# A change to a kernel

A Trainium2 kernel in raw Bass. Each change is traced through the code before it is run; then its result is given, and at the end why.

## The inputs

From the reference program:

~~~python
kernel_name = 'mk_macaron_d1_jaxref_r8_63a2c7'
_drawn_inputs = setup_inputs
def setup_inputs(seed: int=0):
    np.random.seed(seed)
    _w = jnp.asarray
    def _L0_attn_setup():
        import jax, jax.numpy as jnp
        import numpy as np
        HEADS = 16
        DIM_HEAD = 64
        key = jax.random.key(seed)
        ks = jax.random.split(key, 5)
        b, n, dim = (4, 256, 128)
        return {'x': jax.random.normal(ks[0], (b, n, dim), dtype=jnp.float32), 'Wq': jax.random.normal(ks[1], (dim, HEADS * DIM_HEAD), dtype=jnp.float32) * dim ** (-0.5), 'Wkv': jax.random.normal(ks[2], (dim, DIM_HEAD), dtype=jnp.float32) * dim ** (-0.5), 'null_kv': jax.random.normal(ks[3], (DIM_HEAD,), dtype=jnp.float32), 'Wout': jax.random.normal(ks[4], (HEADS * DIM_HEAD, dim), dtype=jnp.float32) * (HEADS * DIM_HEAD) ** (-0.5)}
    _L0_attn_in = _L0_attn_setup()
    def _L0_ffn_setup():
        import jax, jax.numpy as jnp
        import numpy as np
        N_HEADS = 16
        NUM_EXPERTS = 4
        TOP_K = 2
        D_MODEL = 128
        GATE_HID = 128
        key = jax.random.key(seed)
        ks = jax.random.split(key, 12)
        B, T, C, E = (2, 128, D_MODEL, NUM_EXPERTS)
        s = 1.0 / np.sqrt(C)
        return {'hidden_states': jax.random.normal(ks[0], (B, T, C), jnp.float32), 'Wq': jax.random.normal(ks[1], (E, C, C), jnp.float32) * s, 'bq': jnp.zeros((E, C), jnp.float32), 'Wk': jax.random.normal(ks[2], (E, C, C), jnp.float32) * s, 'bk': jnp.zeros((E, C), jnp.float32), 'Wv': jax.random.normal(ks[3], (E, C, C), jnp.float32) * s, 'bv': jnp.zeros((E, C), jnp.float32), 'Wg1': jax.random.normal(ks[4], (C, GATE_HID), jnp.float32) * s, 'bg1': jnp.zeros((GATE_HID,), jnp.float32), 'Wg2': jax.random.normal(ks[5], (GATE_HID, E), jnp.float32) / np.sqrt(GATE_HID), 'bg2': jnp.zeros((E,), jnp.float32), 'Wo': jax.random.normal(ks[6], (C, C), jnp.float32) * s, 'bo': jnp.zeros((C,), jnp.float32)}
    _L0_ffn_in = _L0_ffn_setup()
    _d = {'L0_attn_x': _L0_attn_in['x'], 'L0_attn_Wq': _L0_attn_in['Wq'], 'L0_attn_Wkv': _L0_attn_in['Wkv'], 'L0_attn_null_kv': _L0_attn_in['null_kv'], 'L0_attn_Wout': _L0_attn_in['Wout'], 'L0_ffn_Wq': _L0_ffn_in['Wq'], 'L0_ffn_bq': _L0_ffn_in['bq'], 'L0_ffn_Wk': _L0_ffn_in['Wk'], 'L0_ffn_bk': _L0_ffn_in['bk'], 'L0_ffn_Wv': _L0_ffn_in['Wv'], 'L0_ffn_bv': _L0_ffn_in['bv'], 'L0_ffn_Wg1': _L0_ffn_in['Wg1'], 'L0_ffn_bg1': _L0_ffn_in['bg1'], 'L0_ffn_Wg2': _L0_ffn_in['Wg2'], 'L0_ffn_bg2': _L0_ffn_in['bg2'], 'L0_ffn_Wo': _L0_ffn_in['Wo'], 'L0_ffn_bo': _L0_ffn_in['bo']}
    _x0 = _d['L0_attn_x']
    _d['L0_attn_x'] = jax.random.normal(jax.random.fold_in(jax.random.key(seed), 1), (2, 1024, 128), dtype=_x0.dtype)
    del _x0
    return _d
def setup_inputs(seed=0):
    import zlib
    import numpy as np
    out = dict(_drawn_inputs(seed))
    spreads = {'L0_ffn_bq': (0.0, 0.8),
     'L0_ffn_bk': (0.0, 2.0),
     'L0_ffn_bv': (0.0, 0.1),
     'L0_ffn_bg1': (0.0, 2.0),
     'L0_ffn_bg2': (0.0, 0.8),
     'L0_ffn_bo': (0.0, 0.1)}
    factors = {'L0_ffn_Wg1': 8.0}
    for name, (base, spread) in spreads.items():
        noise = np.random.default_rng([zlib.crc32(name.encode()), seed]).standard_normal(out[name].shape)
        drawn = base * np.exp(spread * noise) if base else spread * noise
        out[name] = jnp.asarray(drawn.astype(out[name].dtype))
    for name, factor in factors.items():
        out[name] = (out[name] * factor).astype(out[name].dtype)
    return out
~~~

## The kernel

This version passes the check below. Parts that the changes do not touch are left out, as marked.

~~~python
from contextlib import ExitStack
import concourse.bass as bass
from concourse import mybir
F32 = mybir.dt.float32
BF16 = mybir.dt.bfloat16
ALU = mybir.AluOpType
ACT = mybir.ActivationFunctionType
AX = mybir.AxisListType.X
P = 128
C = 128
EPS = 1e-5
def build(nc, x_in, a_wq, a_wkv, a_null, a_wout, f_wq, f_bq, f_wk, f_bk, f_wv, f_bv,
          f_wg1, f_bg1, f_wg2, f_bg2, f_wo, f_bo, out):
    B, T, _ = x_in.shape
    NT = T // P
    HALF = 512
    E = f_wq.shape[0]
    FH = 16
    FD = C // FH
    F_SCALE = float(FD) ** -0.5
    UNITS = B * FH
    NB = 4
    SHIFT = 7
    AH, AD = 16, a_wkv.shape[1]
    PAIRS = AH // 2
    A_SCALE = float(AD) ** -0.5
    KEYS = T + 1
    RING = 6
    A_LAG = 3
    MASKED = -1e30
    with ExitStack() as ctx:
        def sb(name, shape, dt=F32):
            return ctx.enter_context(nc.sbuf_tensor(name, shape, dt))
        def sem(name):
            return ctx.enter_context(nc.semaphore(name))
        q_parts_dram = nc.dram_tensor("q_parts_dram", [UNITS, 3, FD, T], BF16)
        k_parts_dram = nc.dram_tensor("k_parts_dram", [UNITS, 3, FD, T], BF16)
        o_dram = nc.dram_tensor("o_dram", [UNITS, 4, 2 * FD, HALF], F32)
        x = sb("x", [P, B * NT, C])
        xn = sb("xn", [P, NT, C])
        xnT = sb("xnT", [P, B, T])
        stats = sb("stats", [P, B * NT, 6])
        mean_var = sb("mean_var", [P, B * NT, 2])
        rstd = sb("rstd", [P, B * NT])
        ident = sb("ident", [P, P])
        eps_col = sb("eps_col", [P, 1])
        ytmp = sb("ytmp", [P, 4, C])
        w_experts = sb("w_experts", [P, E, 4, C])
        w_mix = sb("w_mix", [P, B, 4, C])
        b_experts = sb("b_experts", [P, 2, E])
        b_mix = sb("b_mix", [P, B, 2])
        wg1 = sb("wg1", [P, C])
        wg2 = sb("wg2", [P, E])
        bg1 = sb("bg1", [P, 1])
        bg2 = sb("bg2", [P, E])
        wo = sb("wo", [P, C])
        bo = sb("bo", [P, C])
        tok_sum = sb("tok_sum", [P, B, 2])
        hid = sb("hid", [P, P])
        tri = sb("tri", [P, E, E])
        lg = sb("lg", [P, E])
        g_cmp = sb("g_cmp", [P, E, E])
        g_eq = sb("g_eq", [P, E, E])
        g_s = sb("g_s", [P, 8, E])
        gate = sb("gate", [P, B, E])
        v_unit = sb("v_unit", [P, NB, NT, 32])
        neg_max = sb("neg_max", [P, NB, NT])
        max_parts = sb("max_parts", [P, 32], BF16)
        max_T = sb("max_T", [P, 32], BF16)
        wkv2 = sb("wkv2", [P, 2, AD])
        wout = sb("wout", [P, PAIRS, C])
        null_col = sb("null_col", [P, 1])
        null_sel = sb("null_sel", [P, PAIRS * AH])
        null_out = sb("null_out", [AH, C])
        ident_bf = sb("ident_bf", [P, P], BF16)
        causal = sb("causal", [P, P], BF16)
        wq_pair = sb("wq_pair", [P, 2, 2 * AD])
        a_neg_max = sb("a_neg_max", [P, 2 * NT])
        a_sum = sb("a_sum", [P, 2 * NT])
        a_rsum = sb("a_rsum", [P, 2 * NT])
        p0 = sb("p0", [P, NT, AH])
        p0_T = sb("p0_T", [AH, T])
        ARENA = 146 * 256
        arena = sb("arena", [P, ARENA])
        at = [0]
        def carve(shape, dt=F32, pattern=None, **dims):
            n = 1
            for k in shape:
                n *= k
            words = n if dt == F32 else (n + 1) // 2
            flat = arena[:, at[0]:at[0] + words]
            at[0] += words
            assert at[0] <= ARENA, at[0]
            if dt != F32:
                flat = flat.bitcast(dt)[:, 0:n]
            if len(shape) == 1:
                return flat
            names = "abcdef"[:len(shape)]
            return flat.rearrange(f"p ({' '.join(names)}) -> p {' '.join(names)}", **dict(zip(names, shape)))
        qkf = carve([2, T])
        qkr = carve([2, T])
        parts = carve([2, 3, T], BF16)
        v_all = carve([UNITS, NT, FD])
        probs = carve([2 * NT, HALF])
        o_unit = carve([2, HALF])
        o_all = carve([2, 2, T])
        num = carve([T])
        den = carve([T])
        q_stack = carve([NB, T], BF16)
        k_stack = carve([NB, T], BF16)
        at[0] = 0
        k_a = carve([KEYS + 1], BF16)
        k_b = carve([KEYS + 1], BF16)
        av = carve([NT, AD])
        q_part = carve([3, T], BF16)
        q_rest = carve([T])
        q_s = carve([2, 2, 3, T], BF16)
        a_probs = carve([RING, KEYS + 3])
        probs_T = [carve([2, 4 * (qh + 1), HALF]) for qh in range(2)]
        o_T = carve([PAIRS, T])
        at[0] -= PAIRS * T
        kvf = carve([KEYS + 1])
        kvr = carve([KEYS + 1])
        ps = ctx.enter_context(nc.psum_tensor("ps", [P, 8, HALF], F32))
        EXP_BANK = [0, 1, 2] * 5 + [1]
        MAX_BANK = [3, 5]
        PV_BANK = 7
        S_BANK = [3, 0]
        T_BANK = [5, 6]
# ... lines 130 to 149 left out
        a_exp = sem("a_exp")
# ... lines 151 to 154 left out
        evac_dve = sem("evac_dve")
# ... lines 156 to 195 left out
        max_rows = sem("max_rows")
        scores_done = sem("scores_done")
        probs_ready = sem("probs_ready")
        pv_done = sem("pv_done")
        o_ready = sem("o_ready")
# ... lines 201 to 206 left out
        N_W = 14
        STEPS = [(qh, hh, 4 * qh + k) for qh in range(2) for hh in range(2) for k in range(4)]
        NS = len(STEPS)
        USES = [[(k, min(4, qt + 1 - k)) for k in range(0, qt + 1, 4)] for _, _, qt in STEPS]
        FIRST_USE = [sum(len(USES[s]) for s in range(t)) for t in range(NS)]
        Q_STEPS = (A_LAG + 2, A_LAG + 4)
        N_USES = sum(len(v) for v in USES)
        TB = 2 * NT
        block = ctx.enter_context(nc.Block())
        @block.sync
        def _(sp):
# ... lines 218 to 236 left out
            def store_parts(f, b):
                sp.wait_ge(part3_ready, 4 * f + 4)
                for k, dram in enumerate((q_parts_dram, k_parts_dram)):
                    for i in range(3):
                        sp.dma_start(dram.ap()[b * FH:(b + 1) * FH, i],
                                     parts[:, k, i, :]).then_inc(parts_stored, 16)
            def load_stacks(g, u, ul, first):
                if not first:
                    sp.wait_ge(scores_done, TB * u - TB * (NB - 1))
                qs = q_stack[0:72, g, :]
                sp.dma_start(q_stack[0:72, g, :],
                             q_parts_dram.ap()[bass.ds(ul, 1)].rearrange("u i d t -> u (i d) t").broadcast_to([3, 3 * FD, T])
                             ).then_inc(stacks_loaded[g], 16)
                for j in range(3):
                    sp.dma_start(k_stack[24 * j:24 * j + 24, g, :],
                                 k_parts_dram.ap()[bass.ds(ul, 1), j].broadcast_to([3, FD, T])).then_inc(stacks_loaded[g], 16)
            def store_o(g, u, ul):
                sp.wait_ge(o_ready, u + 1)
                for q in range(4):
                    sp.dma_start(o_dram.ap()[bass.ds(ul, 1), q], o_unit[32 * q:32 * q + 2 * FD, g % 2, :]
                                 ).then_inc(o_stored[g % 2], 16)
            def max_rows_in(g, u):
                sp.wait_ge(max_T_ready, u + 1)
                for part in range(2):
                    for blk in range(4):
                        sp.dma_start(
                            q_stack[96 + part:97 + part, g, :].rearrange("p (t b c) -> p t b c", t=NT, b=4)[:, :, blk, :],
                            max_T[32 * blk + NT * part:32 * blk + NT * part + NT, :]).then_inc(max_rows, 16)
            def ffn(ph):
# ... lines 266 to 272 left out
                def body(ul, first, last):
                    for g in range(NB):
                        u = ph * UNITS + ul + g
                        if not (last and g == NB - 1):
                            max_rows_in((g + 1) % NB, u + 1)
                        if not (first and g == 0):
                            store_o((g - 1) % NB, u - 1, ul + g - 1)
                        if not last:
                            load_stacks(g, u + NB, ul + g + NB, False)
                body(0, True, False)
                with sp.Fori(1, UNITS // NB - 1) as i:
                    body(i * NB, False, False)
                body(UNITS - NB, False, True)
                store_o(NB - 1, (ph + 1) * UNITS - 1, UNITS - 1)
                for b in range(B):
# ... lines 288 to 291 left out
                    for kind in range(2):
                        for g in range(4):
                            sp.dma_start(o_all[:, kind, g // 2, (g % 2) * HALF:(g % 2 + 1) * HALF],
                                         o_dram.ap()[b * FH:(b + 1) * FH, g, kind * FD:(kind + 1) * FD, :]).then_inc(o_loaded, 16)
            def load_wq(par, pg, pl):
                if not isinstance(pg, int) or pg >= 2:
                    sp.wait_ge(proj_done, 2 * pg - 2)
                sp.dma_start(wq_pair[:, par, :], a_wq[:, bass.ds(pl * 2 * AD, 2 * AD)]).then_inc(wq_loaded[par], 16)
            def build_q_s(par, pg):
                sp.wait_ge(q3_ready, 2 * pg + 2)
                if not isinstance(pg, int) or pg >= 2:
                    sp.wait_ge(a_scores, NS * pg - NS)
                for hh in range(2):
                    rows = slice(hh * AD, (hh + 1) * AD)
                    sp.dma_start(q_s[AD:P, par, hh, :, :], q_part[rows, :, :]).then_inc(q_s_loaded[par], 16)
                    sp.dma_start(q_s[0:AD, par, hh, 0:2, :], q_part[rows, 0:2, :]).then_inc(q_s_loaded[par], 16)
                    sp.dma_start(q_s[0:AD, par, hh, 2, :], q_part[rows, 0, :]).then_inc(q_s_loaded[par], 16)
            def attention(b):
                pb = b * PAIRS
                for k in range(2):
                    load_wq(k, pb + k, k)
                build_q_s(0, pb)
                def body(pl, last):
                    for k in range(2):
                        if not (last and k == 1):
                            build_q_s((k + 1) % 2, pb + pl + k + 1)
                        if not last:
                            load_wq(k, pb + pl + k + 2, pl + k + 2)
                body(0, False)
                with sp.Fori(1, PAIRS // 2 - 1) as i:
                    body(i * 2, False)
                body(PAIRS - 2, True)
            ffn(0)
            for b in range(B):
# ... lines 326 to 332 left out
        def _(pool):
# ... lines 334 to 345 left out
            def wait(semaphore, value):
                pool.wait_ge(semaphore, value)
                pool.sem_inc(pool_waited, 1)
# ... lines 349 to 356 left out
            for h in range(2):
                nc.gpsimd.tensor_copy(null_sel[h * AD:(h + 1) * AD, h:h + (PAIRS - 1) * (AH + 2) + 1:AH + 2],
                                      null_col[h * AD:(h + 1) * AD, :].broadcast_to([AD, PAIRS])).then_inc(const_ready, 1)
                pool.wait_ge(const_ready, 12 + h)
            def split(f):
                for c in range(4):
                    k, s = c // 2, slice((c % 2) * HALF, (c % 2 + 1) * HALF)
                    pool.wait_ge(part1_ready, 4 * f + c + 1)
                    nc.gpsimd.tensor_tensor(qkr[:, k, s], qkf[:, k, s], parts[:, k, 0, s], ALU.subtract).then_inc(rest_ready, 1)
                for c in range(4):
                    k, s = c // 2, slice((c % 2) * HALF, (c % 2 + 1) * HALF)
                    pool.wait_ge(part2_ready, 4 * f + c + 1)
                    nc.gpsimd.tensor_tensor(parts[:, k, 2, s], qkr[:, k, s], parts[:, k, 1, s], ALU.subtract).then_inc(part3_ready, 1)
            def prepare(g, u, ul, first):
                if not first:
                    wait(scores_done, TB * u - TB * (NB - 1))
                    wait(pv_done, NT // 2 * u - NT // 2 * (NB - 1))
                nc.gpsimd.memset(q_stack[96:98, g, :], 0.0).then_inc(rows_zeroed, 1)
                wait(rows_zeroed, u + 1)
                nc.gpsimd.tensor_copy(v_unit[:, g, :, 0:FD],
                                      v_all[:, bass.ds(ul, 1), :, :].rearrange("p u k d -> p (u k) d")).then_inc(v_unit_ready, 1)
                wait(v_unit_ready, u + 1)
            def clear_stacks(ph):
                if ph:
                    pool.wait_ge(x_ready, 4 * B)
                nc.gpsimd.memset(q_stack[:, :, :], 0.0).then_inc(stacks_clear, 1)
                nc.gpsimd.memset(k_stack[:, :, :], 0.0).then_inc(stacks_clear, 1)
                pool.wait_ge(stacks_clear, 3 * ph + 2)
                nc.gpsimd.memset(k_stack[96:98, :, :], 1.0).then_inc(stacks_clear, 1)
                pool.wait_ge(stacks_clear, 3 * ph + 3)
            def ffn(ph):
# ... lines 388 to 394 left out
                def body(ul, last):
                    for g in range(NB):
                        if not last or g == 0:
                            prepare((g - 1) % NB, ph * UNITS + ul + g - 1 + NB, ul + g - 1 + NB, False)
# ... lines 399 to 402 left out
            def q_third(pg, h):
                s = slice(h * HALF, (h + 1) * HALF)
                wait(q2_ready, 2 * pg + h + 1)
                nc.gpsimd.tensor_tensor(q_part[:, 2, s], q_rest[:, s], q_part[:, 1, s], ALU.subtract).then_inc(q3_ready, 1)
                wait(q3_ready, 2 * pg + h + 1)
            def normalize(pg, t):
                n = 1 + (STEPS[t][2] + 1) * P
                wait(a_rsum_ready, NS * pg + t + 1)
                nc.gpsimd.tensor_scalar(a_probs[:, t % RING, 1:n], a_probs[:, t % RING, 1:n], a_rsum[:, t:t + 1], 1.0,
                                        ALU.mult, ALU.mult).then_inc(a_normed, 1)
                wait(a_normed, NS * pg + t + 1)
            def attention(b):
                pb = b * PAIRS
                for h in range(2):
                    q_third(pb, h)
                def body(pl, last):
                    for k in range(2):
                        pg = pb + pl + k
                        for t in range(NS):
                            normalize(pg, t)
                            if t - 1 in Q_STEPS and not (last and k == 1):
                                q_third(pg + 1, Q_STEPS.index(t - 1))
# ... lines 425 to 432 left out
        def _(act):
            act.wait_ge(eps_ready, 1)
            act.sem_inc(probs_ready, TB)
            def norm_std(n, b):
                act.wait_ge(mv_ready, n + 1)
                nc.scalar.activation(rstd[:, b * NT:(b + 1) * NT], mean_var[:, b * NT:(b + 1) * NT, 1], ACT.Sqrt,
                                     bias=eps_col[:, 0:1]).then_inc(std_ready, 1)
            def norm_T(n, b):
                for h in range(2):
                    act.wait_ge(xT_done, 2 * n + h + 1)
                    nc.scalar.activation(xnT[:, b, h * HALF:(h + 1) * HALF], ps[:, h, :], ACT.Copy,
                                         accum_out=tok_sum[:, b, h:h + 1]).then_inc(xnT_ready, 1)
            def gates(f, b):
                act.wait_ge(hid_done, f + 1)
                nc.scalar.activation(hid[:, :], ps[:, 6, 0:1].to_broadcast([P, P]), ACT.Relu, bias=bg1[:, 0:1],
                                     scale=1.0 / T).then_inc(hid_ready, 1)
                act.wait_ge(gexp_in, f + 1)
                nc.scalar.activation(g_s[:, 1, :], g_s[:, 0, :], ACT.Exp).then_inc(gexp_out, 1)
            def split(f):
                for c in range(4):
                    k, s = c // 2, slice((c % 2) * HALF, (c % 2 + 1) * HALF)
                    act.wait_ge(qkf_ready, 4 * f + c + 1)
                    if f:
                        act.wait_ge(parts_stored, 96 * f)
                    nc.scalar.activation(parts[:, k, 0, s], qkf[:, k, s], ACT.Copy).then_inc(part1_ready, 1)
                for c in range(4):
                    k, s = c // 2, slice((c % 2) * HALF, (c % 2 + 1) * HALF)
                    act.wait_ge(rest_ready, 4 * f + c + 1)
                    nc.scalar.activation(parts[:, k, 1, s], qkr[:, k, s], ACT.Copy).then_inc(part2_ready, 1)
            def wait(semaphore, value):
                act.wait_ge(semaphore, value)
                act.sem_inc(act_waited, 1)
            def key_parts(b):
                act.wait_ge(av_done, b + 1)
                nc.scalar.activation(av[:, :, :].rearrange("p t d -> p (t d)"), ps[:, 4, :], ACT.Copy).then_inc(av_ready, 1)
                act.wait_ge(kvf_ready, b + 1)
                nc.scalar.activation(k_b[:, 0:KEYS], kvf[:, 0:KEYS], ACT.Copy).then_inc(k_split, 1)
                act.wait_ge(kvr_ready, b + 1)
                nc.scalar.activation(k_a[:, 0:KEYS], kvr[:, 0:KEYS], ACT.Copy).then_inc(k_split, 1)
                act.wait_ge(k3_ready, b + 1)
                nc.scalar.activation(k_a[0:AD, 0:KEYS], kvf[0:AD, 0:KEYS], ACT.Copy).then_inc(keys_ready, 1)
            def q_first(pg, par, h):
                if h == 0 and (not isinstance(pg, int) or pg >= 1):
                    act.wait_ge(q_s_loaded[1 - par], 48 * (pg - 1 - (1 - par)) + 96)
                act.wait_ge(proj_done, 2 * pg + h + 1)
                nc.scalar.activation(q_part[:, 0, h * HALF:(h + 1) * HALF], ps[:, PV_BANK, :], ACT.Copy,
                                     scale=A_SCALE).then_inc(q1_ready, 1)
            def q_second(pg, h, k):
                act.wait_ge(pv_bank_free, k + 1)
                nc.scalar.activation(q_part[:, 1, h * HALF:(h + 1) * HALF], q_rest[:, h * HALF:(h + 1) * HALF],
                                     ACT.Copy).then_inc(q2_ready, 1)
            def a_exps(pg, t):
                qh, hh, qt = STEPS[t]
                n = 1 + (qt + 1) * P
                act.wait_ge(a_max, NS * pg + t + 1)
                if t >= RING or not isinstance(pg, int) or pg >= 1:
                    before, pair = (t - RING, pg) if t >= RING else (NS + t - RING, pg - 1)
                    use = FIRST_USE[before] + len(USES[before]) - 1
                    act.wait_ge(tr_done[use % 2], N_USES // 2 * pair + use // 2 + 1)
                nc.scalar.activation(a_probs[:, t % RING, 0:n],
                                     ps[:, S_BANK[t % 2]:S_BANK[t % 2] + (n + HALF - 1) // HALF, :].rearrange("p a b -> p (a b)")[:, 0:n],
                                     ACT.Exp, bias=a_neg_max[:, t:t + 1], accum_out=a_sum[:, t:t + 1]).then_inc(a_exp, 1)
            def a_evac(pg, t):
                qh, hh, qt = STEPS[t]
                for k, (kt, m) in enumerate(USES[t]):
                    use = FIRST_USE[t] + k
                    if use % 2 == 1:
                        act.wait_ge(tr_done[1], N_USES // 2 * pg + use // 2 + 1)
                        nc.scalar.activation(probs_T[qh][:, hh, kt:kt + m, (qt % 4) * P:(qt % 4 + 1) * P],
                                             ps[:, T_BANK[1], 0:m * P].rearrange("p (k q) -> p k q", q=P), ACT.Copy).then_inc(evac_act, 1)
            def attention(b):
                pb = b * PAIRS
                norm_std(2 + b, b)
                norm_T(2 + b, b)
                key_parts(b)
                for h in range(2):
                    q_first(pb, 0, h)
                    q_second(pb, h, 4 * pb + h)
                def body(pl, first, last):
                    for k in range(2):
                        pg = pb + pl + k
                        for t in range(NS):
                            if t > A_LAG:
                                a_evac(pg, t - A_LAG - 1)
                            elif not (first and k == 0):
                                a_evac(pg - 1, NS + t - A_LAG - 1)
                            a_exps(pg, t)
                            if t in Q_STEPS and not (last and k == 1):
                                q_first(pg + 1, (k + 1) % 2, Q_STEPS.index(t))
                            if t - 1 in Q_STEPS and not (last and k == 1):
                                h = Q_STEPS.index(t - 1)
                                q_second(pg + 1, h, 4 * pg + 2 + h)
                body(0, True, False)
                with act.Fori(1, PAIRS // 2 - 1) as i:
                    body(i * 2, False, False)
                body(PAIRS - 2, False, True)
                for t in range(NS - A_LAG - 1, NS):
                    a_evac(pb + PAIRS - 1, t)
                for h in range(2):
                    act.wait_ge(p0T_done, 2 * b + h + 1)
# ... lines 533 to 536 left out
            def evacuate(g, u):
                act.wait_ge(pv_done, NT // 2 * u + NT // 2)
                act.wait_ge(o_stored[g % 2], 32 * (u - g % 2))
                nc.scalar.activation(o_unit[:, g % 2, :], ps[:, PV_BANK, :], ACT.Copy).then_inc(o_ready, 1)
            def exps(g, u, first):
                for t in range(TB):
                    act.wait_ge(scores_done, TB * u + t + 1)
                    if t % 4 == 0 and not first:
                        act.wait_ge(pv_done, NT // 2 * u - NT // 2 + t // 4 + 1)
                    nc.scalar.activation(probs[:, t, :], ps[:, EXP_BANK[t], :], ACT.Exp, scale=F_SCALE).then_inc(probs_ready, 1)
                    if t == 4 and not first:
                        evacuate((g - 1) % NB, u - 1)
            def ffn(ph):
# ... lines 550 to 554 left out
                def body(ul, first):
                    for g in range(NB):
                        exps(g, ph * UNITS + ul + g, first and g == 0)
                body(0, True)
                with act.Fori(1, UNITS // NB) as i:
                    body(i * NB, False)
# ... lines 561 to 566 left out
        def _(dve):
            made = [0]
            def link(ins):
                made[0] += 1
                ins.then_inc(dve_link, 1)
                dve.wait_ge(dve_link, made[0])
            nc.vector.memset(eps_col[:, :], EPS).then_inc(eps_ready, 1)
            dve.sem_inc(max_read, 2)
            def norm(n, b):
                if n < B:
                    dve.wait_ge(x_loaded[b], 16)
                else:
                    dve.wait_ge(x_ready, 2 * (n - B) + 2)
                for t in range(b * NT, (b + 1) * NT):
# ... lines 581 to 594 left out
            def gating(f, b):
# ... lines 596 to 617 left out
                for e in range(E):
# ... lines 619 to 621 left out
                    if e == 0:
                        nc.vector.tensor_scalar(bm, be, ge, None, ALU.mult)
                        link(nc.vector.tensor_scalar(wm, we, ge, None, ALU.mult))
                    else:
                        nc.vector.scalar_tensor_tensor(bm, be, ge, bm, ALU.mult, ALU.add)
                        ins = nc.vector.scalar_tensor_tensor(wm, we, ge, wm, ALU.mult, ALU.add)
                        if e < E - 1:
                            link(ins)
                        else:
                            ins.then_inc(mix_ready, 1)
            def project(f, b):
# ... lines 633 to 648 left out
            def maxima(g, u):
                for t in range(NT):
                    dve.wait_ge(max_scores, NT * u + t + 1)
                    bank = MAX_BANK[t % 2]
                    nc.vector.tensor_reduce(neg_max[:, g, t:t + 1], ps[:, bank:bank + 2, :].rearrange("p a b -> p (a b)"), AX,
                                            ALU.max, negate=True).then_inc(max_read, 1)
                dve.wait_ge(max_read, 2 + NT * u + NT)
                nc.vector.tensor_copy(max_parts[:, 0:NT], neg_max[:, g, :]).then_inc(max_link, 1)
# ... lines 657 to 661 left out
            def finish(f, b):
# ... lines 663 to 667 left out
                for g in range(2):
                    xs = x[:, b * NT + 4 * g:b * NT + 4 * g + 4, :]
                    dve.wait_ge(y_done, 2 * f + g + 1)
                    n = f if f < B else f + B
                    dve.wait_ge(x_ready, 2 * n + g)
                    nc.vector.tensor_tensor(ytmp[:, :, :], ps[:, g, :].rearrange("p (t c) -> p t c", c=C),
# ... lines 674 to 677 left out
            def keys(b):
                if b:
                    dve.wait_ge(x_ready, 2 * B + 2 * b)
                for h in range(2):
                    dve.wait_ge(kv_done, 2 * b + h + 1)
                    ins = nc.vector.tensor_copy(kvf[:, 1 + h * HALF:1 + (h + 1) * HALF], ps[:, 2 + h, :])
                nc.vector.tensor_copy(kvf[:, 0:1], null_col[:, :]).then_inc(kvf_ready, 1)
                dve.wait_ge(k_split, 2 * b + 1)
                nc.vector.tensor_tensor(kvr[:, 0:KEYS], kvf[:, 0:KEYS], k_b[:, 0:KEYS], ALU.subtract).then_inc(kvr_ready, 1)
                dve.wait_ge(k_split, 2 * b + 2)
                nc.vector.tensor_tensor(k_b[0:AD, 0:KEYS], kvr[0:AD, 0:KEYS], k_a[0:AD, 0:KEYS], ALU.subtract).then_inc(k3_ready, 1)
            def q_rests(pg, h):
                if h == 0 and (not isinstance(pg, int) or pg >= 1):
                    dve.wait_ge(q3_ready, 2 * pg)
                dve.wait_ge(q1_ready, 2 * pg + h + 1)
                s = slice(h * HALF, (h + 1) * HALF)
                nc.vector.scalar_tensor_tensor(q_rest[:, s], ps[:, PV_BANK, :], A_SCALE, q_part[:, 0, s], ALU.mult,
                                               ALU.subtract).then_inc(pv_bank_free, 1)
            def a_maximum(pg, t):
                n = 1 + (STEPS[t][2] + 1) * P
                dve.wait_ge(a_scores, NS * pg + t + 1)
                nc.vector.tensor_reduce(a_neg_max[:, t:t + 1],
                                        ps[:, S_BANK[t % 2]:S_BANK[t % 2] + (n + HALF - 1) // HALF, :].rearrange("p a b -> p (a b)")[:, 0:n],
                                        AX, ALU.max, negate=True).then_inc(a_max, 1)
            def a_recip(pg, pl, t):
                qh, hh, qt = STEPS[t]
                dve.wait_ge(a_exp, NS * pg + t + 1)
                nc.vector.reciprocal(a_rsum[:, t:t + 1], a_sum[:, t:t + 1]).then_inc(a_rsum_ready, 1)
                dve.wait_ge(a_rsum_ready, NS * pg + t + 1)
                nc.vector.tensor_tensor(p0[:, qt, bass.ds(2 * pl + hh, 1)], a_probs[:, t % RING, 0:1], a_rsum[:, t:t + 1],
                                        ALU.mult).then_inc(p0_ready, 1)
            def a_evac(pg, t):
                qh, hh, qt = STEPS[t]
                for k, (kt, m) in enumerate(USES[t]):
                    use = FIRST_USE[t] + k
                    if use % 2 == 0:
                        dve.wait_ge(tr_done[0], N_USES // 2 * pg + use // 2 + 1)
                        nc.vector.tensor_copy(probs_T[qh][:, hh, kt:kt + m, (qt % 4) * P:(qt % 4 + 1) * P],
                                              ps[:, T_BANK[0], 0:m * P].rearrange("p (k q) -> p k q", q=P)).then_inc(evac_dve, 1)
            def o_evac(pg, pl, qh):
                dve.wait_ge(apv_done, 2 * pg + qh + 1)
                nc.vector.tensor_scalar(o_T[:, bass.ds(pl, 1), qh * HALF:(qh + 1) * HALF].rearrange("p a b -> p (a b)"),
                                        ps[:, PV_BANK, :], 1.0, None, ALU.mult).then_inc(pv_bank_free, 1)
            def attention(b):
                pb = b * PAIRS
                norm(2 + b, b)
                keys(b)
                for h in range(2):
                    q_rests(pb, h)
                def body(pl, first, last):
                    for k in range(2):
                        pg = pb + pl + k
                        for t in range(NS):
                            if t > A_LAG:
                                a_evac(pg, t - A_LAG - 1)
                            elif not (first and k == 0):
                                a_evac(pg - 1, NS + t - A_LAG - 1)
                            if t >= 1:
                                a_recip(pg, pl + k, t - 1)
                            elif not (first and k == 0):
                                a_recip(pg - 1, pl + k - 1, NS - 1)
                            a_maximum(pg, t)
                            if t == A_LAG + 1 and not (first and k == 0):
                                o_evac(pg - 1, pl + k - 1, 1)
                            if t in Q_STEPS and not (last and k == 1):
                                q_rests(pg + 1, Q_STEPS.index(t))
                            if t == 9 + A_LAG:
                                o_evac(pg, pl + k, 0)
                body(0, True, False)
                with dve.Fori(1, PAIRS // 2 - 1) as i:
                    body(i * 2, False, False)
                body(PAIRS - 2, False, True)
                a_recip(pb + PAIRS - 1, PAIRS - 1, NS - 1)
                for t in range(NS - A_LAG - 1, NS):
                    a_evac(pb + PAIRS - 1, t)
                o_evac(pb + PAIRS - 1, PAIRS - 1, 1)
                for g in range(2):
                    dve.wait_ge(ay_done, 2 * b + g + 1)
                    xs = x[:, b * NT + 4 * g:b * NT + 4 * g + 4, :].rearrange("p t c -> p (t c)")
                    nc.vector.tensor_tensor(xs, ps[:, g, :], xs, ALU.add).then_inc(x_ready, 1)
            def ffn(ph):
                for b in range(B):
                    norm(2 * ph * B + b, b)
                    gating(ph * B + b, b)
                    project(ph * B + b, b)
                with dve.Fori(0, UNITS // NB) as i:
                    for g in range(NB):
                        maxima(g, ph * UNITS + i * NB + g)
                for b in range(B):
                    finish(ph * B + b, b)
            ffn(0)
            for b in range(B):
                attention(b)
            ffn(1)
        @block.tensor
        def _(pe):
            pe.wait_ge(const_ready, 7)
            pe.wait_ge(w_loaded, 16 * 12)
            def norm_T(n, b):
                for h in range(2):
                    pe.wait_ge(xn_ready, 2 * n + h + 1)
                    for t in range(4):
                        ins = nc.tensor.transpose(ps[:, h, t * P:(t + 1) * P], xn[:, 4 * h + t, :], ident[:, :])
                    ins.then_inc(xT_done, 1)
            def gates(n, f, b):
                pe.wait_ge(xnT_ready, 2 * n + 2)
                for h in range(2):
                    ins = nc.tensor.matmul(ps[:, 6, 0:1], wg1[:, :], tok_sum[:, b, h:h + 1], start=h == 0, stop=h == 1)
                ins.then_inc(hid_done, 1)
                pe.wait_ge(hid_ready, f + 1)
                nc.tensor.matmul(ps[:, 6, 8:8 + E], hid[:, :], wg2[:, :], start=True, stop=True).then_inc(logits_done, 1)
            def project(f, b):
                pe.wait_ge(mix_ready, f + 1)
                if f:
                    pe.wait_ge(qkf_ready, 4 * f)
                    pe.wait_ge(v_ready, 2 * f)
                for c in range(4):
                    nc.tensor.matmul(ps[:, 2 + c, :], w_mix[:, b, c // 2, :], xnT[:, b, (c % 2) * HALF:(c % 2 + 1) * HALF],
                                     start=True, stop=True).then_inc(qk_done, 1)
                for g in range(2):
                    for t in range(4):
                        ins = nc.tensor.matmul(ps[:, 6 + g, t * C:(t + 1) * C], xnT[:, b, (4 * g + t) * P:(4 * g + t + 1) * P],
                                               w_mix[:, b, 2, :], start=True, stop=True)
                    ins.then_inc(vproj_done, 1)
            def max_tile(g, u, t):
                if t == 0:
                    pe.wait_ge(stacks_loaded[g], 64 // NB * (u - g) + 64)
                    pe.wait_ge(rows_zeroed, u + 1)
                pe.wait_ge(max_read, NT * u + t + 1)
                bank = MAX_BANK[t % 2]
                for h in range(2):
                    ins = nc.tensor.matmul(ps[:, bank + h, :], q_stack[:, g, t * P:(t + 1) * P],
                                           k_stack[:, g, h * HALF:(h + 1) * HALF], start=True, stop=True)
                ins.then_inc(max_scores, 1)
            def score_tiles(g, u, kt):
                if kt == 0:
                    pe.wait_ge(max_rows, 128 * u + 128 + 16)
                for h in range(2):
                    t = 2 * kt + h
                    bank = EXP_BANK[t]
                    before = max([s for s in range(t) if EXP_BANK[s] == bank] + [max(s for s in range(TB) if EXP_BANK[s] == bank) - TB
                                                                                 if t < 3 else -TB])
                    pe.wait_ge(probs_ready, TB + TB * u + before + 1)
                    ins = nc.tensor.matmul(ps[:, bank, :], k_stack[:, g, kt * P:(kt + 1) * P],
                                           q_stack[:, g, h * HALF:(h + 1) * HALF], start=True, stop=True)
                    ins.then_inc(scores_done, 1)
            def values(g, u, j):
                if j == 0:
                    pe.wait_ge(v_unit_ready, u + 1)
                    pe.wait_ge(o_ready, u)
                pe.wait_ge(probs_ready, TB + TB * u + 4 * j + 4)
                for t in range(4 * j, 4 * j + 4):
                    col = 32 * (t % 4)
                    ins = nc.tensor.matmul(ps[col:col + 32, PV_BANK, :], v_unit[:, g, t // 2, :], probs[:, t, :],
                                           start=j == 0, stop=j == NT // 2 - 1)
                ins.then_inc(pv_done, 1)
            LAG = 2
            def unit(g, u, first, ahead):
                for kt in range(NT):
                    score_tiles(g, u, kt)
                    if kt < NT - SHIFT and ahead > 0:
                        max_tile((g + 1) % NB, u + 1, SHIFT + kt)
                    elif kt >= NT - SHIFT and ahead > 1:
                        max_tile((g + 2) % NB, u + 2, kt - (NT - SHIFT))
                    if kt % 2 == 1:
                        j = kt // 2 - 1
                        if j >= 0:
                            values(g, u, j)
                        elif not first:
                            values((g - 1) % NB, u - 1, NT // 2 - 1)
            def finish(f, b):
                pe.wait_ge(on_ready, f + 1)
                for g in range(2):
                    for t in range(4):
                        ins = nc.tensor.matmul(ps[:, g, t * C:(t + 1) * C], num[:, (4 * g + t) * P:(4 * g + t + 1) * P],
                                               wo[:, :], start=True, stop=True)
                    ins.then_inc(y_done, 1)
            def keys(b):
                pe.wait_ge(xnT_ready, 2 * (2 + b) + 2)
                for h in range(2):
                    nc.tensor.matmul(ps[:, 2 + h, :], wkv2[:, :, :].rearrange("p a b -> p (a b)"), xnT[:, b, h * HALF:(h + 1) * HALF],
                                     start=True, stop=True).then_inc(kv_done, 1)
                for t in range(NT):
                    ins = nc.tensor.matmul(ps[:, 4, t * AD:(t + 1) * AD], xnT[:, b, t * P:(t + 1) * P], wkv2[:, 0, :],
                                           start=True, stop=True)
                ins.then_inc(av_done, 1)
            def queries(pg, k, b, par, h):
                if h == 0:
                    pe.wait_ge(wq_loaded[par], 8 * (pg - par) + 16)
                if not isinstance(pg, int) or k > 0:
                    pe.wait_ge(pv_bank_free, k)
                nc.tensor.matmul(ps[:, PV_BANK, :], wq_pair[:, par, :], xnT[:, b, h * HALF:(h + 1) * HALF],
                                 start=True, stop=True).then_inc(proj_done, 1)
            def a_score_tile(pg, par, t):
                qh, hh, qt = STEPS[t]
                n = 1 + (qt + 1) * P
                if t == 0:
                    pe.wait_ge(q_s_loaded[par], 48 * (pg - par) + 96)
                if t >= 2 or not isinstance(pg, int) or pg >= 1:
                    pe.wait_ge(a_exp, NS * pg + t - 1)
                cols = slice(qt * P, (qt + 1) * P)
                for c0 in range(0, n, HALF):
                    c1 = min(n, c0 + HALF)
                    m0, m1 = max(c0, 1 + qt * P), c1
                    bank = S_BANK[t % 2] + c0 // HALF
                    passes = [(q_s[:, par, hh, k, cols], key[:, c0:c1], 0, c1 - c0) for k, key in enumerate((k_a, k_a, k_b))]
                    if m1 > m0:
                        passes.append((ident_bf[:, :], causal[:, m0 - 1 - qt * P:m1 - 1 - qt * P], m0 - c0, m1 - c0))
                    for k, (lhs, rhs, o0, o1) in enumerate(passes):
                        ins = nc.tensor.matmul(ps[:, bank, o0:o1], lhs, rhs, start=k == 0, stop=k == len(passes) - 1)
                ins.then_inc(a_scores, 1)
            def a_transposes(pg, t):
                qh, hh, qt = STEPS[t]
                pe.wait_ge(a_normed, NS * pg + t + 1)
                for k, (kt, m) in enumerate(USES[t]):
                    use = FIRST_USE[t] + k
                    if use >= 2 or not isinstance(pg, int) or pg >= 1:
                        pe.wait_ge(evac_act if use % 2 else evac_dve, N_USES // 2 * pg + use // 2)
                    for j in range(m):
                        ins = nc.tensor.transpose(ps[:, T_BANK[use % 2], j * P:(j + 1) * P],
                                                  a_probs[:, t % RING, 1 + (kt + j) * P:1 + (kt + j + 1) * P], ident[:, :])
                    ins.then_inc(tr_done[use % 2], 1)
            def a_values(pg, qh, k0):
                last = [s for s in range(NS) if STEPS[s][0] == qh][-1]
                done = (FIRST_USE[last] + len(USES[last])) // 2
                pe.wait_ge(evac_dve, N_USES // 2 * pg + done)
                pe.wait_ge(evac_act, N_USES // 2 * pg + done)
                pe.wait_ge(pv_bank_free, k0)
                nk = 4 * (qh + 1)
                for kt in range(nk):
                    q0 = max(0, kt - 4 * qh) * P
                    for hh in range(2):
                        ins = nc.tensor.matmul(ps[hh * AD:(hh + 1) * AD, PV_BANK, q0:HALF], av[:, kt, :],
                                               probs_T[qh][:, hh, kt, q0:HALF], start=kt == 0, stop=kt == nk - 1)
                ins.then_inc(apv_done, 1)
            def attention(b):
                pb = b * PAIRS
                norm_T(2 + b, b)
                keys(b)
                for h in range(2):
                    queries(pb, 4 * pb + h, b, 0, h)
                pe.wait_ge(keys_ready, b + 1)
                pe.wait_ge(av_ready, b + 1)
                def body(pl, first, last):
                    for k in range(2):
                        pg = pb + pl + k
                        for t in range(NS):
                            a_score_tile(pg, k, t)
                            if t >= A_LAG:
                                a_transposes(pg, t - A_LAG)
                            elif not (first and k == 0):
                                a_transposes(pg - 1, NS + t - A_LAG)
                            if t == A_LAG and not (first and k == 0):
                                a_values(pg - 1, 1, 4 * (pg - 1) + 5)
                            if t in Q_STEPS and not (last and k == 1):
                                h = Q_STEPS.index(t)
                                queries(pg + 1, 4 * pg + 2 + h, b, (k + 1) % 2, h)
                            if t == 8 + A_LAG:
                                a_values(pg, 0, 4 * pg + (2 if last and k == 1 else 4))
                body(0, True, False)
                with pe.Fori(1, PAIRS // 2 - 1) as i:
                    body(i * 2, False, False)
                body(PAIRS - 2, False, True)
                pg = pb + PAIRS - 1
                for t in range(NS - A_LAG, NS):
                    a_transposes(pg, t)
                a_values(pg, 1, 4 * pg + 3)
                pe.wait_ge(p0_ready, NS * (pg + 1))
                pe.wait_ge(a_exp, NS * (pg + 1))
                for h in range(2):
                    for t in range(4):
                        ins = nc.tensor.transpose(ps[0:AH, 2 + h, t * P:(t + 1) * P], p0[:, 4 * h + t, :], ident[:, :])
                    ins.then_inc(p0T_done, 1)
                if b == 0:
                    pe.wait_ge(const_ready, 13)
                    for p in range(PAIRS):
                        ins = nc.tensor.matmul(ps[0:AH, 4, 0:C], null_sel[:, p * AH:(p + 1) * AH], wout[:, p, :],
                                               start=p == 0, stop=p == PAIRS - 1)
                    ins.then_inc(null_done, 1)
                    pe.wait_ge(null_ready, 1)
                pe.wait_ge(p0T_ready, 2 * b + 2)
                pe.wait_ge(pv_bank_free, 4 * (pg + 1))
                for g in range(2):
                    for t in range(4):
                        tok = slice((4 * g + t) * P, (4 * g + t + 1) * P)
                        for p in range(PAIRS):
                            nc.tensor.matmul(ps[:, g, t * C:(t + 1) * C], o_T[:, p, tok], wout[:, p, :], start=p == 0, stop=False)
                        ins = nc.tensor.matmul(ps[:, g, t * C:(t + 1) * C], p0_T[:, tok], null_out[:, :], start=False, stop=True)
                    ins.then_inc(ay_done, 1)
            def ffn(ph):
# ... lines 968 to 992 left out
_INS = ["L0_attn_x", "L0_attn_Wq", "L0_attn_Wkv", "L0_attn_null_kv", "L0_attn_Wout", "L0_ffn_Wq", "L0_ffn_bq", "L0_ffn_Wk",
        "L0_ffn_bk", "L0_ffn_Wv", "L0_ffn_bv", "L0_ffn_Wg1", "L0_ffn_bg1", "L0_ffn_Wg2", "L0_ffn_bg2", "L0_ffn_Wo", "L0_ffn_bo"]
def kernel(**inputs):
# ... lines 996 to 1001 left out
    for name in _INS:
        a = _np.ascontiguousarray(inputs[name])
        arrays[f"in_{name}"] = a
        args.append(nc.dram_tensor(f"in_{name}", a.shape, _mybir.dt.from_np(a.dtype), kind="ExternalInput").ap())
    x_shape = inputs["L0_attn_x"].shape
    args.append(nc.dram_tensor("out_0", x_shape, _mybir.dt.float32, kind="ExternalOutput").ap())
# ... lines 1008 to 1011 left out
~~~

## The check

Each version is built for the chip and then run in the instruction-level simulator with its race detector on. The run must end, and the outputs must be finite and agree with the reference within bounds. A version can fail by a data race, a semaphore race, a deadlock, NaN or inf, wrong values, a read of memory that it has not written, or a refusal by the build. The simulator fills memory that was never written with NaN and refuses most reads of bytes that still belong to an earlier tile.

## Change 1, to the kernel above

~~~diff
--- before.py
+++ after.py
@@ -26,7 +26,7 @@
     A_SCALE = float(AD) ** -0.5
     KEYS = T + 1
     RING = 6
-    A_LAG = 3
+    A_LAG = 4
     MASKED = -1e30
     with ExitStack() as ctx:
         def sb(name, shape, dt=F32):
@@ -732,10 +732,10 @@
                                 a_evac(pg, t - A_LAG - 1)
                             elif not (first and k == 0):
                                 a_evac(pg - 1, NS + t - A_LAG - 1)
-                            if t >= 1:
-                                a_recip(pg, pl + k, t - 1)
+                            if t >= 2:
+                                a_recip(pg, pl + k, t - 2)
                             elif not (first and k == 0):
-                                a_recip(pg - 1, pl + k - 1, NS - 1)
+                                a_recip(pg - 1, pl + k - 1, NS + t - 2)
                             a_maximum(pg, t)
                             if t == A_LAG + 1 and not (first and k == 0):
                                 o_evac(pg - 1, pl + k - 1, 1)
@@ -747,7 +747,8 @@
                 with dve.Fori(1, PAIRS // 2 - 1) as i:
                     body(i * 2, False, False)
                 body(PAIRS - 2, False, True)
-                a_recip(pb + PAIRS - 1, PAIRS - 1, NS - 1)
+                for t in range(NS - 2, NS):
+                    a_recip(pb + PAIRS - 1, PAIRS - 1, t)
                 for t in range(NS - A_LAG - 1, NS):
                     a_evac(pb + PAIRS - 1, t)
                 o_evac(pb + PAIRS - 1, PAIRS - 1, 1)
~~~

### Trace

1. Hunks.
   - Hunk 1: `A_LAG` goes from 3 to 4. It moves the PE's `a_transposes(pg, t - A_LAG)`, both `a_evac` calls, `a_values` (t 4 and 12), `o_evac` (t 5 and 13), `Q_STEPS` (now 6, 8) and the drain loops. Memory touched: the `a_probs` ring (`RING` stays 6), banks 5/6 and bank 7.
   - Hunk 2: DVE `a_recip` runs two steps late, over `a_sum`, `a_rsum`, `p0`. For t 0 and 1 it takes steps 14 and 15 of pair pg-1.
   - Hunk 3: the tail runs `a_recip` for steps 14 and 15.

2. Transpose banks. `USES` has one entry for steps 0..7 and two for 8..15, so `N_USES` = 8 + 16 = 24, which is even. Can the PE at step t stick in `a_transposes(t-4)`? It waits for evacuation of use-2, which belongs to step t-5 or earlier. Both evacuators take step t-5 at their own step t, after `a_maximum(t-1)` and `a_exps(t-1)`, which need only score t-1. PE step t-1 has already issued the t-5 transposes. No cycle there.

3. Bank 7. DVE order in a pair is `o_evac(pg-1,1)` at 5, `q_rests` at 6 and 8, `o_evac(pg,0)` at 13. PE order is `a_values(pg-1,1)` at 4, `queries` at 6 and 8, `a_values(pg,0)` at 12. For pg=1 the free count is 5 before the first, wanted 4*0+5 = 5; then 6, and `queries` wants 4+2 = 6. The wait in `a_values(pg-1,1)` needs evacuation of step 15, done at evacuator step 4 (16+4-5 = 15). `a_values(pg,0)` at 12 needs step 7, evacuated at 12. The counts agree.

4. Late reciprocal and Pool. `normalize(7)` now waits for DVE step 9, and `q_third(pg+1,0)` sits behind it. Does DVE step 8 or 9 need that third? `q_rests(pg+1,1)` needs `q1_ready`, from `q_first`, from `queries`, which needs only `pv_bank_free`; the `q3_ready` wait of `q_rests` with h=0 covers the preceding pair. Pool therefore catches up without blocking DVE.

5. Reciprocal indices. t=0 gives NS+0-2 = 14, t=1 gives 15; the first pair skips these and the tail does both. `a_sum[:, 14]` is rewritten only at step 14 of the next pair. The `p0` multiply for step 14 reads slot 2 at DVE step 0, before `a_maximum(pg,2)`, whose `a_max` releases `a_exps(pg,2)`. VectorE is strict FIFO by the Trainium skill's TensorE page, and this read is ahead of the release. That closes it.

6. Ring reuse inside a pair. `a_exps(t)` for t>=6 waits on `tr_done` of step t-6, which used the same slot, t % 6. The PE does that at step t-2, so slot and wait match.

7. Ring reuse across pairs. For t<6 the wait names step `NS + t - RING` = 10+t, but slots are `t % RING`, and 16 is not a multiple of 6. Step 10 used slot 4; slot 0 was last used by step 12. Slots 0..3 were last used by 12..15. What orders `a_exps(1,0)` after the step-12 transposes of pair 0?
   - `tr_done`: step 10 has last use 13, so the wait is `tr_done[1] >= 7`. Step 12 has uses 16 and 17, needing 9.
   - `a_max` for (1,0) follows `a_scores` for (1,0). With lag 3 the PE did transposes(12) at step 15, ahead of that score tile; the same page says matmuls complete in program order. With lag 4, PE step 0 runs `a_score_tile(1,0)` and only then `a_transposes(0, 16+0-4 = 12)`.
   - ACT step 0 does `a_evac(0, 11)`, which waits for step 11 only. DVE step 0 does `a_evac(0,11)` and `a_recip(0,14)`; neither waits on transposes of 12.

   Thus ACT writes `a_probs[:, 0, 0:129]` while the PE's transposes of step 12 read columns from 1 of slot 0, and nothing orders them. Steps 1, 2, 3 repeat this with 13, 14, 15. Pool's `normalize(0,12)` on slot 0 is likewise unordered with ACT's write, since only `a_rsum_ready`, not `a_normed`, lies behind the score tile.

8. Later trips. For pg=2, t=0, the same pattern recurs in the `Fori` body. For t=4 the slot is 4 and step 10 is the right user, so that wait holds. The tail loops drain transposes 12..15 and evacuations 11..15, matching lag 4.

9. Weighing. No cycle of waits was found, so the run should reach pair 1. There the first fault is the unordered overwrite of ring slots 0..3; overwritten probabilities would also spoil values, but the missing order is met first by the race detector. The forecast is a data race between ScalarE's `a_exps(1,0)` and the slot-0 accesses still pending for step 12.

Verdict before the run: it fails with a data race (chance of passing: 4 in 100).

### Result

The version failed with a data race.

~~~text
RaceCondition: Single-core race (core 0)
WRITE(arena) without proper synchronization with prior op READ(arena) which is PE instruction #1783, but this WRITE is only synchronized with PE instructions through #1782.
Prior Instruction I-9894 :  PE Matmult wait:S[evac_dve]>=8 out=[dt.float32@ps_set+2560:[[4096, 128], [1, 128]]] in=[dt.float32@ident_set:[[128, 128], [1, 128]], dt.float32@arena_set+10243:[[37376, 128], [1, 128]]] start_tensor_calc=True stop_tensor_calc=True is_transpose=True tile_size=(128, 128) tile_position=(0, 0) 
Current Instruction I-3211 : ACT Activation wait:S[tr_done_1]>=7 out=[dt.float32@arena_set+10242:[[37376, 128], [1, 129]], dt.float32@a_sum_set:[[16, 128], [1, 1]]] in=[dt.float32@ps_set+1536:[[4096, 128], [1, 129]], dt.float32@a_neg_max_set:[[16, 128], [1, 1]], 1, 0] func=ActivationFunctionType.Exp  update:S[a_exp]++1
~~~

## Trying a fix

Step 7: ACT's wait `tr_done_1` >= 7 covers step 10, while the PE read at 10243, waiting `evac_dve` >= 8, is use 16 of step 12, in slot 0, which ACT overwrites from 10242. The wait must name the previous pair's last step in that slot.

~~~diff
--- before.py
+++ after.py
@@ -487,5 +487,5 @@
                 act.wait_ge(a_max, NS * pg + t + 1)
                 if t >= RING or not isinstance(pg, int) or pg >= 1:
-                    before, pair = (t - RING, pg) if t >= RING else (NS + t - RING, pg - 1)
+                    before, pair = (t - RING, pg) if t >= RING else (max(s for s in range(NS) if s % RING == t % RING), pg - 1)
                     use = FIRST_USE[before] + len(USES[before]) - 1
                     act.wait_ge(tr_done[use % 2], N_USES // 2 * pair + use // 2 + 1)
~~~

Slots 0 to 5 now wait for steps 12, 13, 14, 15, 10 and 11; step 12 gives `tr_done[1]` >= 9 for pg 1. Its transposes follow `a_normed`, so Pool is ordered too. The risk is a cycle at t 0 to 3, but PE issues transposes 12 to 15 there after the matching score tile, and their reciprocals and evacuations precede the blocked exponentials. Bank counts and the arena are unchanged. A hidden fault in left-out lines is the remaining doubt. Chance of passing: 92 in 100.

The patched version passed the check.

The pass confirms the ring wait with lag 4, late reciprocals and `RING` 6 kept; no hunk was run alone, and the patched version was not run on a chip. The patch cures the fault. At steps 0 to 3 an exponential now waits for transposes behind its own score tile. "their reciprocals and evacuations precede" is half false: transposes 12 need step 11's evacuation; step 12's comes at evacuator step 1.

## Why change 1 failed

The rule is from the code plus the message: a slot's overwrite must be ordered after its last read. `NS + t - RING` names that reader only if `RING` divides `NS`. At lag 3, PE order covered slots 0 to 3, as each old transpose preceded the score tile behind the exponential. The overview page calls unsynchronised access by parallel engines a real hazard; whether the write would win on a chip is not run.

The trace in hindsight. Step 7 decided it. Step 8 reasons falsely in "step 10 is the right user, so that wait holds": step 10 is the last user of slot 4, but for t = 4 the failing wait names step 10 + 4 = 14. It does hold, because it is stronger than slot 4 needs, and PE step 2 issues the transposes of step 14. The patched version waits for step 10 there. Step 2 is false where it says that `a_maximum(t-1)` and `a_exps(t-1)` "need only score t-1": `a_exps` also waits for `tr_done`, as steps 6 and 7 say. In the version of change 1 that wait names transposes that the PE issues at its step t-3, so the conclusion of step 2 stands. The second exposure named in step 7, Pool's `normalize(0,12)`, is closed by the same wait, since the step-12 transposes follow its `a_normed`. The late reciprocal of steps 4 and 5 stays as the change wrote it.

To carry over. When a pipeline lag changes over a ring whose size does not divide the steps per pair, recompute for the first steps of the next pair which step last used each slot, and check that the wait names it or a later step, or that the engine's order still covers it.
